# A change to a kernel

A Trainium2 kernel in Tile for eight cores. Each change is traced through the code before it is run; then its result is given, and at the end why.

## The inputs

From the reference program:

~~~python
kernel_name = 'mk_sandwich_d1_jaxref_r8_98fb61'
~~~

The reference program's inputs, by name, type and shape, before any split over the cores:

~~~text
L0_attn_x: bfloat16 [1, 2048, 128]
L0_attn_W_hg: bfloat16 [256, 128]
L0_attn_W_out: bfloat16 [128, 128]
L0_ffn_wqkv: bfloat16 [2, 128, 1536]
L0_ffn_q_scale: bfloat16 [2, 64]
L0_ffn_k_scale: bfloat16 [2, 64]
L0_ffn_wo: bfloat16 [2, 512, 128]
L0_ffn_ln_g: bfloat16 [2, 128]
L0_ffn_ln_b: bfloat16 [2, 128]
L0_ffn_w1: bfloat16 [2, 128, 682]
L0_ffn_b1: bfloat16 [2, 682]
L0_ffn_w2: bfloat16 [2, 341, 128]
L0_ffn_b2: bfloat16 [2, 128]
~~~

## The kernel

This version passes the check below.

~~~python
import numpy as np
import ml_dtypes
import concourse.bass as bass
from concourse import mybir
BF = mybir.dt.bfloat16
F32 = mybir.dt.float32
ACT = mybir.ActivationFunctionType
ALU = mybir.AluOpType
AX = mybir.AxisListType
GROUPS = [list(range(8))]
T = 384
OFF = 100
Q0 = 64
W = T - Q0
def input_shard_spec():
    return {}
def _tables():
    e = np.arange(32) * 2.0
    inv = 1.0 / 10000.0 ** (e / 64.0)
    t = np.arange(T, dtype=np.float64)
    f = inv[:, None] * t[None, :]
    base = (e + 0.4 * 64) / (1.4 * 64)
    sc = base[:, None] ** ((t - T // 2) / 32.0)[None, :]
    planes = (8.0 * np.cos(f) * sc, 8.0 * np.sin(f) * sc, np.cos(f) / sc, np.sin(f) / sc)
    tab = np.stack([np.concatenate([m] * 4, 0) for m in planes], 1)
    return tab.astype(ml_dtypes.bfloat16)
def _masks():
    kk = np.arange(128)[:, None]
    i = np.arange(64)[None, :]
    band = (kk - 64 <= i) & (kk >= i)
    m = np.zeros((2, 128, 2, 64))
    for r in range(2):
        for w in (1, 2):
            ok = band.copy()
            if r == 0:
                qpos, kpos = 64 * w + i, 64 * (w - 1) + kk
                ok &= (kpos >= OFF) | (qpos < OFF)
            m[r, :, w - 1, :] = np.where(ok, 0.0, -30000.0)
    g = np.where(band, 0.0, -30000.0)
    return m, g
def kernel(tc, ins, outs):
    nc = tc.nc
    out = outs[0]
    x = ins["L0_attn_x"]
    V, S, G, PE, SP = nc.vector, nc.scalar, nc.gpsimd, nc.tensor, nc.sync
    tab_d = nc.inline_tensor(_tables(), name="rope_tab")
    mdyn, mgen = _masks()
    cst = np.zeros((128, 776), np.float32)
    cst[:, 0:128] = np.eye(128)
    cst[:, 128:256] = np.eye(128) - 1.0 / 128
    cst[:, 256:448] = np.concatenate([mgen] * 3, 1)
    for h in range(4):
        cst[32 * h : 32 * h + 32, 448 + h] = 1.0
    cst[:, 452] = 1.0 / 128
    cst[:, 456:520] = 1.0
    for h in range(4):
        cst[h, 520 + 32 * h : 520 + 32 * h + 32] = 1.0
        cst[4 + h, 648 + 32 * h : 648 + 32 * h + 32] = 1.0
    cst_d = nc.inline_tensor(cst.astype(ml_dtypes.bfloat16), name="cst")
    per = np.zeros((2, 128, 130), np.float32)
    per[:, :, 0:128] = mdyn.reshape(2, 128, 128)
    per[1, :, 128] = 1.0
    per[0, OFF:, 129] = 1.0
    per[1, :, 129] = 1.0
    per_d = nc.inline_tensor(per.astype(ml_dtypes.bfloat16), name="percore")
    idf_d = nc.inline_tensor(np.eye(128, dtype=np.float32), name="idf")
    with (
        tc.sbuf_pool(name="c", bufs=1) as cp,
        tc.sbuf_pool(name="w", bufs=2) as wp,
        tc.psum_pool(name="px", bufs=1) as pxp,
        tc.psum_pool(name="pb", bufs=2) as pbp,
        tc.psum_pool(name="ps", bufs=3) as psp,
    ):
        def ps(shape, dt=F32):
            return psp.tile(shape, dt, name="ps", tag="ps")
        def big():
            return pbp.tile([128, 2, 512], F32, name="big", tag="big")
        pid = SP.partition_id()
        g0 = nc.s_assert_within(pid * 252 + (1948 - 2048 * ((pid + 7) // 8)), 0, 1948, skip_runtime_bounds_check_because="pid is in 0..7")
        g1 = nc.s_assert_within(pid * 252, 0, 1764, skip_runtime_bounds_check_because="pid is in 0..7")
        first = nc.s_assert_within((pid + 7) // 8, 0, 1, skip_runtime_bounds_check_because="pid is in 0..7")
        xt = cp.tile([128, 3, 128], BF, name="xt")
        SP.dma_start(out=xt[:, 1:3, :], in_=x[0, bass.ds(g1 + 28, 256), :].rearrange("(n p) d -> p n d", p=128))
        SP.dma_start(out=xt[0:OFF, 0, :], in_=x[0, bass.ds(g0, OFF), :])
        SP.dma_start(out=xt[OFF:128, 0, :], in_=x[0, bass.ds(g1, 28), :])
        pc = cp.tile([128, 130], BF, name="pc")
        SP.dma_start(out=pc[:], in_=per_d[bass.ds(first, 1), :, :].rearrange("o p c -> p (o c)"))
        nz = pc[:, 128:129]
        xr = cp.tile([128, 2, 128], BF, name="xr")
        SP.dma_start(out=xr[:], in_=x[0, bass.ds(g1 + 28, 256), :].rearrange("(p n) d -> p n d", n=2))
        cs = cp.tile([128, 776], BF, name="cs")
        whg_n = cp.tile([128, 2, 128], BF, name="whg_n")
        raw = cp.tile([2, 128], BF, name="raw")
        rows = cp.tile([2, 4 * 128], BF, name="rows")
        rows2 = cp.tile([2, 2 * 128 + 682], BF, name="rows2")
        wout_n = cp.tile([128, 128], BF, name="wout_n")
        tab = cp.tile([128, 4, T], BF, name="tab")
        wqkv = cp.tile([128, 2, 1536], BF, name="wqkv")
        wo = cp.tile([128, 2, 4, 128], BF, name="wo")
        w1 = cp.tile([128, 2, 682], BF, name="w1")
        w2 = cp.tile([128, 2, 3, 128], BF, name="w2")
        b2r = cp.tile([1, 2, 128], BF, name="b2r")
        idf = cp.tile([128, 128], F32, name="idf")
        S.dma_start(out=cs[:], in_=cst_d[:, :])
        S.dma_start(out=whg_n[:], in_=ins["L0_attn_W_hg"].rearrange("(c p) d -> p c d", p=128))
        S.dma_start(out=raw[:, 0:64], in_=ins["L0_ffn_q_scale"][:, :])
        S.dma_start(out=raw[:, 64:128], in_=ins["L0_ffn_k_scale"][:, :])
        S.dma_start(out=tab[:, 2:4, :], in_=tab_d[:, 2:4, :])
        G.dma_start(out=rows2[:, 0:128], in_=ins["L0_ffn_ln_g"][:, :])
        G.dma_start(out=rows2[:, 128:256], in_=ins["L0_ffn_ln_b"][:, :])
        G.dma_start(out=rows2[:, 256:938], in_=ins["L0_ffn_b1"][:, :])
        SP.dma_start(out=tab[:, 0:2, :], in_=tab_d[:, 0:2, :])
        SP.dma_start(out=wqkv[:, 0, :], in_=ins["L0_ffn_wqkv"][0, :, :])
        SP.dma_start(out=wout_n[:], in_=ins["L0_attn_W_out"][:, :])
        SP.dma_start(out=w1[:], in_=ins["L0_ffn_w1"].rearrange("l p c -> p l c"))
        SP.dma_start(out=wqkv[:, 1, :], in_=ins["L0_ffn_wqkv"][1, :, :])
        for l in range(2):
            SP.dma_start(out=wo[:, l, :, :], in_=ins["L0_ffn_wo"][l, :, :].rearrange("(c p) d -> p c d", p=128))
        for l in range(2):
            SP.dma_start(out=w2[:, l, 0:2, :], in_=ins["L0_ffn_w2"][l, 0:256, :].rearrange("(c p) d -> p c d", p=128))
        SP.dma_start(out=w2[0:85, :, 2, :], in_=ins["L0_ffn_w2"][:, 256:341, :].rearrange("l p d -> p l d"))
        SP.dma_start(out=b2r[:], in_=ins["L0_ffn_b2"][:, :].rearrange("(o l) d -> o l d", o=1))
        SP.dma_start(out=idf[:], in_=idf_d[:, :])
        ident = cs[:, 0:128]
        cmat = cs[:, 128:256]
        sel4 = cs[:, 448:452]
        invn = cs[:, 452:453]
        ones64 = cs[:, 456:520]
        hsq, hsk = cs[0:8, 520:648], cs[0:8, 648:776]
        eps = cp.tile([128, 1], F32, name="eps")
        onesr = cp.tile([1, W], BF, name="onesr")
        hs = cp.tile([128, T], BF, name="hs")
        h2 = cp.tile([128, T], BF, name="h2")
        sq2 = cp.tile([128, T], BF, name="sq2")
        zer = cp.tile([128, T], BF, name="zer")
        sts = cp.tile([128, 8], F32, name="sts")
        nzf = cp.tile([128, 1], F32, name="nzf")
        msk = cp.tile([128, 5, 64], BF, name="msk")
        sqs = {(g, s): cp.tile([128, 2, T], BF, name=f"sq{g}{s}") for g in range(2) for s in range(2)}
        qk = {(g, s): cp.tile([128, 2, T], BF, name=f"qk{g}{s}") for g in range(2) for s in range(2)}
        X = pxp.tile([128, 512], F32, name="X")
        ldall = cp.tile([128, 2, 4, W], F32, name="ldall")
        chk = cp.tile([128, 2, 20], F32, name="chk")
        XA = cp.tile([128, W], F32, name="XA")
        fin = cp.tile([128, 3, 128], BF, name="fin")
        okf = cp.tile([128, 40], BF, name="okf")
        ch2 = cp.tile([128, 40], F32, name="ch2")
        oki = cp.tile([1, 1], mybir.dt.int32, name="oki")
        st = cp.tile([128, 3, 6], F32, name="stf")
        WARM = T + 8
        def warm(k, start=False):
            for _ in range(k):
                PE.matmul(X[:, WARM:512], lhsT=zer[:, 0:128], rhs=zer[:, 0 : 512 - WARM], start=start, stop=True, skip_group_check=True)
        def warm2(t, k):
            for _ in range(k):
                PE.matmul(t[:, 0:256], lhsT=zer[:, 0:128], rhs=zer[:, 0:256], start=True, stop=True, skip_group_check=True)
        SET6 = "natural_log_exp_and_others"
        ENG = mybir.EngineType
        def tcols(n):
            return slice(0, 128) if n == 0 else slice(127 + n, T, 2)
        def accum(cols, lhsT, rhs, start=False, stop=False):
            for p in range(2):
                c = slice(cols.start + p, cols.stop + p, cols.step)
                PE.matmul(X[64 * p : 64 * p + 64, c], lhsT=lhsT[:, 64 * p : 64 * p + 64], rhs=rhs, start=start, stop=stop, skip_group_check=True)
        def ln_exp(dst, src, n, scale=1.0, bias=None):
            t = wp.tile([128, 24], F32, name="lnt")
            if bias is None:
                S.activation(out=t[:, 0:n], in_=src, func=ACT.Ln, scale=scale)
            else:
                S.activation(out=t[:, 0:n], in_=src, func=ACT.Ln, scale=scale, bias=bias)
            S.activation(out=dst, in_=t[:, 0:n], func=ACT.Exp, scale=-0.5)
        def ln_stats(srcs):
            st = wp.tile([128, 3, 6], F32, name="st")
            mv = wp.tile([128, 3, 2], F32, name="mv")
            for n in (1, 2, 0):
                V.bn_stats(out=st[:, n, :], in_=srcs(n))
            for n in (1, 2, 0):
                V.bn_aggr(out=mv[:, n, :], in_=st[:, n, :])
            r = wp.tile([128, 3], F32, name="r")
            ln_exp(r[:], mv[:, :, 1], 3, bias=eps[:])
            return mv, r
        with tc.manual_schedule(engines={ENG.Activation, ENG.DVE, ENG.PE, ENG.Pool}):
            S.preload_act_table_set(SET6)
            V.memset(zer[:], 0.0)
            V.memset(eps[:], 1e-5)
            V.memset(onesr[:], 1.0)
            V.memset(sq2[:, 0:64], 0.0)
            for g in range(2):
                V.memset(sqs[g, 0][:, :, 0:64], 0.0)
            V.memset(sts[:, 0:1], 0.0)
            V.memset(X[:, 0:1], 0.0)
            vpid = V.partition_id()
            every = cp.tile([128, 8, 2], F32, name="every")
            exchange = tc.collective(replica_groups=GROUPS, shared_outs=[every[:]], sems=1)
            cc = exchange.__enter__()
            warm(24, True)
            for s in range(2):
                G.tensor_copy(
                    out=rows[:, 256 * s : 256 * s + 256].rearrange("l (a h e) -> l a h e", a=2, h=4),
                    in_=raw[:, 64 * s : 64 * s + 64].rearrange("l (a e) -> l a e", a=2).unsqueeze(2).to_broadcast([2, 2, 4, 32]),
                )
            whg = cp.tile([128, 2, 128], BF, name="whg")
            pt = ps([128, 2, 128], BF)
            for c in range(2):
                PE.transpose(pt[:, c, :], whg_n[:, c, :], ident)
            V.tensor_copy(out=whg[:], in_=pt[:])
            warm(12, True)
            mv, r = ln_stats(lambda n: xt[:, n, :])
            S.preload_act_table_set("sigmoid_and_others")
            xn = cp.tile([128, 3, 128], BF, name="xn")
            pt = ps([128, T], BF)
            for n in (1, 2, 0):
                V.tensor_scalar(out=xn[:, n, :], in0=xt[:, n, :], scalar1=mv[:, n, 0:1], scalar2=r[:, n : n + 1], op0=ALU.subtract, op1=ALU.mult)
                PE.transpose(pt[:, 128 * n : 128 * n + 128], xn[:, n, :], ident)
            xnT = cp.tile([128, T], BF, name="xnT")
            V.tensor_copy(out=xnT[:], in_=pt[:])
            ph = big()
            PE.matmul(ph[:, 0, 0:T], lhsT=whg[:, 0, :], rhs=xnT[:], start=True, stop=True)
            PE.matmul(ph[:, 1, 0:T], lhsT=whg[:, 1, :], rhs=xnT[:], start=True, stop=True)
            vecf = cp.tile([128, 2, 12], F32, name="vecf")
            pvec = ps([128, 4, 2], BF)
            for j in range(4):
                PE.transpose(pvec[:, j, :], rows[:, 128 * j : 128 * j + 128], ident[0:2, 0:2])
            V.tensor_copy(out=vecf[:, :, 0:4].rearrange("p l j -> p j l"), in_=pvec[:])
            TA = cp.tile([128, 2, 2, 2, 2, T], BF, name="TA")
            def tables(E, l, s):
                E.tensor_scalar(out=TA[:, l, s, 0, :, :], in0=tab[:, 2 * s : 2 * s + 2, :], scalar1=vecf[:, l, 2 * s : 2 * s + 1], scalar2=None, op0=ALU.mult)
                E.tensor_scalar(out=TA[:, l, s, 1, 0, :], in0=tab[:, 2 * s + 1, :], scalar1=vecf[:, l, 2 * s + 1 : 2 * s + 2], scalar2=-1.0, op0=ALU.mult, op1=ALU.mult)
                E.tensor_scalar(out=TA[:, l, s, 1, 1, :], in0=tab[:, 2 * s, :], scalar1=vecf[:, l, 2 * s + 1 : 2 * s + 2], scalar2=None, op0=ALU.mult)
            wsp = cp.tile([128, 2, 2, 2, 2, 128], BF, name="wsp")
            def split_w(l):
                src = wqkv[:, l, 0:1024].rearrange("p (s h a e) -> p s h a e", s=4, h=4, a=2)
                for a in range(2):
                    G.tensor_copy(
                        out=wsp[:, l, :, :, a, :].rearrange("p s g (h e) -> p (s g) h e", h=4),
                        in_=src[:, :, :, a, :],
                    )
            split_w(0)
            sh = cp.tile([128, T], BF, name="sh")
            sg = cp.tile([128, T], BF, name="sg")
            at = cp.tile([128, T], F32, name="at")
            ga = cp.tile([128, T], BF, name="ga")
            gb = cp.tile([128, T], BF, name="gb")
            bt = cp.tile([128, T], BF, name="bt")
            H = cp.tile([128, 253], F32, name="H")
            hl = cp.tile([128, T], BF, name="hl")
            junk = cp.tile([128, 252], F32, name="junk")
            def sig(a, b):
                S.activation(out=sh[:, a:b], in_=ph[:, 0, a:b], func=ACT.Sigmoid)
                S.activation(out=sg[:, a:b], in_=ph[:, 1, a:b], func=ACT.Sigmoid)
                S.activation(out=at[:, a:b], in_=ph[:, 1, a:b], func=ACT.Sigmoid, scale=-1.0)
            def gb_(a, b):
                V.tensor_scalar(out=ga[:, a:b], in0=sh[:, a:b], scalar1=0.5, scalar2=None, op0=ALU.min)
                V.scalar_tensor_tensor(out=gb[:, a:b], in0=ph[:, 0, a:b], scalar=0.0, in1=ga[:, a:b], op0=ALU.max, op1=ALU.add)
                V.tensor_tensor(out=bt[:, a:b], in0=gb[:, a:b], in1=sg[:, a:b], op=ALU.mult)
            sig(0, 252)
            gb_(0, 252)
            V.tensor_tensor(out=at[:, OFF : OFF + 1], in0=at[:, OFF : OFF + 1], in1=nz, op=ALU.mult)
            V.tensor_tensor_scan(out=H[:, 0:252], data0=at[:, 0:252], data1=bt[:, 0:252], initial=0.0, op0=ALU.mult, op1=ALU.add)
            V.tensor_scalar(out=junk[:], in0=at[:, 0:252], scalar1=1.0, scalar2=None, op0=ALU.mult, op1=ALU.mult, accum_out=H[:, 252:253])
            (recv,) = cc.sems
            inc = cc.remote_dma_broadcast_einops(every[:], H[:, 251:253], remote_sem=recv, repeat="R p f -> S p R f")
            cc.wait_inc(recv, inc, acquire=[every[:]])
            exchange.__exit__(None, None, None)
            sig(252, T)
            split_w(1)
            w1c = cp.tile([128, 2, 682], BF, name="w1c")
            w1g = cp.tile([128, 2, 682], BF, name="w1g")
            b1e = cp.tile([128, 2, 6], F32, name="b1e")
            lbb = cp.tile([128, 2], BF, name="lbb")
            def ffn_w(E, l):
                E.tensor_scalar(out=w1g[:, l, :], in0=w1[:, l, :], scalar1=vecf[:, l, 4:5], scalar2=None, op0=ALU.mult)
            def ffn_b(l):
                pb = ps([128, 6])
                for g in range(2):
                    for c in range(3):
                        n = 128 if c < 2 else 85
                        o = 341 * g + 128 * c
                        PE.matmul(pb[0:n, 3 * g + c : 3 * g + c + 1], lhsT=w1[:, l, o : o + n], rhs=lbb[:, l : l + 1], start=True, stop=True)
                for c in range(3):
                    n = 128 if c < 2 else 85
                    V.tensor_tensor(out=b1e[0:n, l, c::3], in0=pb[0:n, c::3], in1=vecf[0:n, l, 6 + c :: 3], op=ALU.add)
            def ffn_c(l):
                for a, b in ((0, 341), (341, 682)):
                    pcm = ps([128, 512])
                    PE.matmul(pcm[:, 0 : b - a], lhsT=cmat, rhs=w1g[:, l, a:b], start=True, stop=True)
                    V.tensor_copy(out=w1c[:, l, a:b], in_=pcm[:, 0 : b - a])
            S.preload_act_table_set(SET6)
            S.copy(out=hl[:, 0:252], in_=H[:, 0:252])
            wout = cp.tile([128, 128], BF, name="wout")
            pt = ps([128, 128])
            PE.matmul(pt[:], lhsT=wout_n[:], rhs=cmat, start=True, stop=True)
            S.copy(out=wout[:], in_=pt[:])
            gb_(252, T)
            V.tensor_tensor_scan(out=hl[:, 252:T], data0=at[:, 252:T], data1=bt[:, 252:T], initial=H[:, 251:252], op0=ALU.mult, op1=ALU.add)
            cpr = cp.tile([128, T], BF, name="cpr")
            V.tensor_tensor_scan(out=cpr[:], data0=at[:], data1=zer[:], initial=1.0, op0=ALU.mult, op1=ALU.add)
            pv = ps([128, 8, 2], BF)
            for j in range(2):
                PE.transpose(pv[:, j, :], rows2[:, 128 * j : 128 * j + 128], ident[0:2, 0:2])
            for g in range(2):
                for c in range(3):
                    n = 128 if c < 2 else 85
                    o = 256 + 341 * g + 128 * c
                    PE.transpose(pv[0:n, 2 + 3 * g + c, :], rows2[:, o : o + n], ident[0:2, 0:2])
            V.tensor_copy(out=vecf[:, :, 4:6].rearrange("p l j -> p j l"), in_=pv[:, 0:2, :])
            V.tensor_copy(out=lbb[:], in_=pv[:, 1, :])
            for c in range(3):
                n = 128 if c < 2 else 85
                V.tensor_copy(out=vecf[0:n, :, 6 + c :: 3][:, :, 0:2].rearrange("p l j -> p j l"), in_=pv[0:n, 2 + c :: 3, :][:, 0:2, :])
            warm(16, True)
            po = ps([128, 3, 128])
            for n in range(3):
                PE.matmul(po[:, n, :], lhsT=hl[:, tcols(n)], rhs=wout[:], start=(n == 0), stop=False, skip_group_check=True)
            V.tensor_tensor_scan(out=sts[:, 1:8], data0=every[:, 0:7, 1], data1=every[:, 0:7, 0], initial=0.0, op0=ALU.mult, op1=ALU.add)
            woutc = cp.tile([128, 128], BF, name="woutc")
            carry = cp.tile([128, 1], F32, name="carry")
            V.tensor_copy(out=carry[:], in_=sts[:, bass.ds(vpid, 1)])
            V.tensor_scalar(out=woutc[:], in0=wout[:], scalar1=carry[:], scalar2=None, op0=ALU.mult)
            for n in range(3):
                PE.matmul(po[:, n, :], lhsT=cpr[:, tcols(n)], rhs=woutc[:], start=False, stop=(n == 2), skip_group_check=True)
            ffn_w(G, 0)
            tables(G, 1, 1)
            tables(V, 0, 1)
            tables(V, 0, 0)
            warm(38, True)
            qb = cp.tile([128, 3], F32, name="qb")
            scr = cp.tile([128, 3, 128], BF, name="scr")
            for n in range(3):
                S.activation(out=scr[:, n, :], in_=po[:, n, :], func=ACT.Square, accum_out=qb[:, n : n + 1])
            rb = cp.tile([128, 3], F32, name="rb")
            ln_exp(rb[:], qb[:], 3, scale=1.0 / 128, bias=eps[:])
            x1 = cp.tile([128, 3, 128], F32, name="x1")
            for n in (1, 2, 0):
                V.scalar_tensor_tensor(out=x1[:, n, :], in0=po[:, n, :], scalar=rb[:, n : n + 1], in1=xt[:, 0, :] if n == 0 else xr[:, n - 1, :], op0=ALU.mult, op1=ALU.add)
            mv, r = ln_stats(lambda n: x1[:, n, :])
            V.tensor_copy(out=nzf[:], in_=nz)
            V.tensor_copy(out=msk[:, 0:2, :], in_=pc[:, 0:128].rearrange("p (w q) -> p w q", q=64))
            V.tensor_copy(out=msk[:, 2:5, :], in_=cs[:, 256:448].rearrange("p (w q) -> p w q", q=64))
            y = cp.tile([128, 3, 128], BF, name="y")
            warm(6, True)
            for i, n in enumerate((1, 2, 0)):
                V.tensor_scalar(out=y[:, n, :], in0=x1[:, n, :], scalar1=mv[:, n, 0:1], scalar2=r[:, n : n + 1], op0=ALU.subtract, op1=ALU.mult)
            def shifted(dst, lo):
                S.copy(out=dst[:, lo:T], in_=X[:, lo:T])
                S.activation(out=dst[64:128, OFF : OFF + 1], in_=X[64:128, OFF : OFF + 1], func=ACT.Copy, scale=nzf[64:128, :])
            def layer(l, exact):
                K0 = 64 * l
                pj, ab, sums, ssp, tps = {}, {}, {}, {}, {}
                def lo_(s):
                    return Q0 if s == 0 else K0
                def proj(g, s):
                    pj[g, s] = big()
                    for a in range(2):
                        PE.matmul(pj[g, s][:, a, lo_(s) : T], lhsT=wsp[:, l, s, g, a, :], rhs=hs[:, lo_(s) : T], start=True, stop=True)
                def evac(g, s):
                    ab[g, s] = wp.tile([128, 2, T], BF, name="ab", bufs=4)
                    if (g, s) == (0, 1):
                        for a in range(2):
                            S.copy(out=ab[g, s][:, a, lo_(s) : T], in_=pj[g, s][:, a, lo_(s) : T])
                    else:
                        S.copy(out=ab[g, s][:, :, lo_(s) : T], in_=pj[g, s][:, :, lo_(s) : T])
                def square(E, g, s):
                    d = sqs[g, s][:, :, lo_(s) : T]
                    if E is S:
                        S.activation(out=d, in_=ab[g, s][:, :, lo_(s) : T], func=ACT.Square)
                    else:
                        E.tensor_tensor(out=d, in0=ab[g, s][:, :, lo_(s) : T], in1=ab[g, s][:, :, lo_(s) : T], op=ALU.mult)
                def ssq(g, s):
                    if s == 1:
                        ssp[g] = ps([128, 3, 8])
                    for n in range(3):
                        for a in range(2):
                            PE.matmul(ssp[g][:, n, 4 * s : 4 * s + 4], lhsT=sqs[g, s][:, a, 128 * n : 128 * n + 128], rhs=sel4, start=(a == 0), stop=(a == 1), skip_group_check=True)
                def prods(g, s, mid=None):
                    lo = lo_(s)
                    tps[g, s] = []
                    for a in range(2):
                        t = wp.tile([128, 2, T], BF, name=f"tp{a}")
                        V.tensor_tensor(out=t[:, :, lo:T], in0=ab[g, s][:, a, lo:T].unsqueeze(1).to_broadcast([128, 2, T - lo]), in1=TA[:, l, s, a, :, lo:T], op=ALU.mult)
                        if a == 0 and mid is not None:
                            mid()
                        tps[g, s].append(t)
                def add(E, g, s):
                    lo = lo_(s)
                    sums[g, s] = wp.tile([128, 2, T], BF, name=f"sm{g}{s}", bufs=1)
                    E.tensor_tensor(out=sums[g, s][:, :, lo:T], in0=tps[g, s][0][:, :, lo:T], in1=tps[g, s][1][:, :, lo:T], op=ALU.add)
                rns, rTs, prts, pbs = {}, {}, {}, {}
                def norm1(g):
                    ss = wp.tile([128, 24], F32, name="ss")
                    V.tensor_scalar(out=ss[:], in0=ssp[g][:].rearrange("p n h -> p (n h)"), scalar1=1e-24, scalar2=None, op0=ALU.max)
                    rns[g] = wp.tile([128, 3, 8], BF, name="rn")
                    ln_exp(rns[g][:].rearrange("p n h -> p (n h)"), ss[:], 24)
                def norm2a(g):
                    prt = ps([8, T], BF)
                    for n in range(3):
                        PE.transpose(prt[:, 128 * n : 128 * n + 128], rns[g][:, n, :], ident)
                    prts[g] = prt
                def norm2b(g):
                    rTs[g] = wp.tile([8, T], BF, name="rT")
                    V.tensor_copy(out=rTs[g][:], in_=prts[g][:])
                def norm3a(g, s):
                    lo = lo_(s)
                    pbs[g, s] = ps([128, T])
                    PE.matmul(pbs[g, s][:, lo:T], lhsT=hsq if s == 0 else hsk, rhs=rTs[g][:, lo:T], start=True, stop=True)
                def norm3b(g, s):
                    lo = lo_(s)
                    V.tensor_tensor(out=qk[g, s][:, :, lo:T], in0=pbs[g, s][:, lo:T].unsqueeze(1).to_broadcast([128, 2, T - lo]), in1=sums[g, s][:, :, lo:T], op=ALU.mult)
                va = wp.tile([128, 3, 512], BF, name="va")
                vb = wp.tile([128, 2, 512], BF, name="vb")
                pvs = {}
                def vproj(ns):
                    pvs[ns] = big()
                    for i, n in enumerate(ns):
                        PE.matmul(pvs[ns][:, i, :], lhsT=hs[:, 128 * n : 128 * n + 128], rhs=wqkv[:, l, 1024:1536], start=True, stop=True)
                def vcopy(ns):
                    S.copy(out=va[:, ns[0] : ns[-1] + 1, :], in_=pvs[ns][:, 0 : len(ns), :])
                pT = wp.tile([128, 8, W], BF, name="pT")
                oT = wp.tile([128, 4, W], BF, name="oT")
                pxs = {}
                def masks(c):
                    pxs[c] = big()
                    for i in range(2):
                        PE.matmul(pxs[c][:, i, 0:W], lhsT=ident, rhs=msk[:].rearrange("p w q -> p (w q)"), start=True, stop=False, skip_group_check=True)
                def rowmax(c):
                    g, j = c // 2, c % 2
                    for i in range(2):
                        p = 64 * j + 32 * i
                        nm = wp.tile([128, 5], BF, name="nm")
                        V.memset(nm[:], 0.0)
                        for ws in ((1, 2, 3, 4), (5,)):
                            pm = ps([64, 4, 128])
                            for k, w in enumerate(ws):
                                PE.matmul(pm[:, k, :], lhsT=msk[:, w - 1, :], rhs=ident, start=(k == 0), stop=False, skip_group_check=True)
                            for k, w in enumerate(ws):
                                for a in range(2):
                                    PE.matmul(pm[:, k, :], lhsT=qk[g, 0][p : p + 32, a, 64 * w : 64 * (w + 1)], rhs=qk[g, 1][p : p + 32, a, 64 * (w - 1) : 64 * (w + 1)], start=False, stop=(k == len(ws) - 1 and a == 1), skip_group_check=True, tile_position=(p, 0))
                            V.tensor_reduce(out=nm[0:64, ws[0] - 1 : ws[-1]], in_=pm[:, 0 : len(ws), :], axis=AX.X, op=ALU.max, negate=True)
                        for w in range(1, 6):
                            PE.matmul(pxs[c][:, i, 64 * (w - 1) : 64 * w], lhsT=nm[:, w - 1 : w].to_broadcast([128, 128]), rhs=ident[:, 0:64], start=False, stop=False, skip_group_check=True)
                def sims(c):
                    g, j = c // 2, c % 2
                    px = pxs[c]
                    if exact:
                        rowmax(c)
                    for w in range(1, 6):
                        for a in range(2):
                            for i in range(2):
                                p = 64 * j + 32 * i
                                PE.matmul(px[:, i, 64 * (w - 1) : 64 * w], lhsT=qk[g, 1][p : p + 32, a, 64 * (w - 1) : 64 * (w + 1)], rhs=qk[g, 0][p : p + 32, a, 64 * w : 64 * (w + 1)], start=False, stop=(w == 5 and a == 1), skip_group_check=True, tile_position=(p, 0))
                    S.activation(out=pT[:, 2 * c : 2 * c + 2, :], in_=px[:, :, 0:W], func=ACT.Exp)
                pos = {}
                def attn_mm(c):
                    den, num = pos[c] = ps([128, W]), ps([128, W])
                    for i in range(2):
                        h = 2 * c + i
                        PE.matmul(den[64 * i : 64 * i + 64, :], lhsT=ones64, rhs=pT[:, h, :], start=True, stop=True, skip_group_check=True)
                    for w in (1, 3, 5, 2, 4):
                        for i in range(2):
                            h = 2 * c + i
                            vv = va[:, (w - 1) // 2, :] if w % 2 else vb[:, w // 2 - 1, :]
                            PE.matmul(num[64 * i : 64 * i + 64, 64 * (w - 1) : 64 * w], lhsT=vv[:, 64 * h : 64 * h + 64], rhs=pT[:, h, 64 * (w - 1) : 64 * w], start=True, stop=True, skip_group_check=True)
                def attn_norm(c):
                    den, num = pos[c]
                    ld = ldall[:, l, c, :]
                    S.activation(out=ld, in_=den[:], func=ACT.Ln)
                    rc = wp.tile([128, W], BF, name="rc")
                    S.activation(out=rc[:], in_=ld, func=ACT.Exp, scale=-1.0)
                    V.tensor_tensor(out=oT[:, c, :], in0=num[:], in1=rc[:], op=ALU.mult)
                def wo_mm(c):
                    accum(slice(Q0, T), wo[:, l, c, :], oT[:, c, :], stop=(c == 3))
                jk = ps([128, 512])
                warm2(jk, 6 if l == 0 else 4)
                shifted(hs, K0)
                proj(0, 1)
                proj(0, 0)
                evac(0, 1)
                evac(0, 0)
                prods(0, 1)
                add(G, 0, 1)
                proj(1, 1)
                warm(8)
                square(S, 0, 1)
                square(V, 0, 0)
                evac(1, 1)
                ssq(0, 1)
                ssq(0, 0)
                prods(0, 0)
                add(G, 0, 0)
                norm1(0)
                proj(1, 0)
                evac(1, 0)
                prods(1, 1)
                add(G, 1, 1)
                warm(10)
                norm2a(0)
                vproj((0, 1))
                norm2b(0)
                norm3a(0, 1)
                norm3a(0, 0)
                warm(5)
                square(S, 1, 1)
                square(S, 1, 0)
                vcopy((0, 1))
                prods(1, 0)
                vproj((2,))
                vcopy((2,))
                SP.dma_start(out=vb[0:64, :, :], in_=va[64:128, 0:2, :])
                SP.dma_start(out=vb[64:128, :, :], in_=va[0:64, 1:3, :])
                ssq(1, 1)
                ssq(1, 0)
                warm(8)
                norm3b(0, 1)
                norm1(1)
                norm3b(0, 0)
                add(V, 1, 0)
                norm2a(1)
                masks(0)
                norm2b(1)
                sims(0)
                norm3a(1, 1)
                norm3b(1, 1)
                norm3a(1, 0)
                norm3b(1, 0)
                masks(1)
                sims(1)
                masks(2)
                warm(4)
                attn_mm(0)
                masks(3)
                attn_norm(0)
                sims(2)
                sims(3)
                warm(6)
                attn_mm(1)
                attn_norm(1)
                warm(8)
                attn_mm(2)
                attn_norm(2)
                warm(6)
                attn_mm(3)
                attn_norm(3)
                if not exact:
                    SP.dma_start(
                        out=chk[:, l, :],
                        in_=ldall[0:128:64, l, :, :].rearrange("s c q -> s (c q)").rearrange("s (x f) -> s x f", f=20),
                    )
                warm(6)
                if l == 0 and not exact:
                    tables(G, 1, 0)
                    ffn_w(G, 1)
                for c in range(4):
                    wo_mm(c)
                shifted(h2, Q0)
                if not exact:
                    ffn_b(l)
                    ffn_c(l)
                jk = ps([128, 512])
                warm2(jk, 1)
                if l == 1:
                    for p in range(2):
                        V.tensor_copy(out=XA[64 * p : 64 * p + 64, :], in_=X[64 * p : 64 * p + 64, Q0 + p : T + p])
                pc_ = ps([128, T])
                PE.matmul(pc_[:, Q0:T], lhsT=cmat, rhs=h2[:, Q0:T], start=True, stop=True)
                S.activation(out=sq2[:, Q0:T], in_=pc_[:, Q0:T], func=ACT.Square)
                warm2(jk, 3)
                pv = ps([128, 3])
                for n in range(3):
                    PE.matmul(pv[:, n : n + 1], lhsT=sq2[:, 128 * n : 128 * n + 128], rhs=invn, start=True, stop=True)
                r2 = wp.tile([128, 3], BF, name="r2")
                ln_exp(r2[:], pv[:], 3, bias=eps[:])
                S.preload_act_table_set("gelu_and_others")
                pb = ps([128, T])
                for n in range(3):
                    a = Q0 if n == 0 else 0
                    PE.matmul(pb[:, 128 * n + a : 128 * n + 128], lhsT=r2[:, n : n + 1].to_broadcast([128, 128]), rhs=ident[:, a:128], start=True, stop=True, skip_group_check=True)
                warm2(jk, 2)
                hn = wp.tile([128, W], BF, name="hn")
                V.tensor_tensor(out=hn[:], in0=pb[:, Q0:T], in1=h2[:, Q0:T], op=ALU.mult)
                hg = wp.tile([128, 3, W], BF, name="hg")
                pas = []
                for c in range(3):
                    n = 128 if c < 2 else 85
                    if c % 2 == 0:
                        t = big()
                    pg, pa = ps([128, W])[0:n, :], t[0:n, c % 2, 0:W]
                    PE.matmul(pg, lhsT=w1c[:, l, 341 + 128 * c : 341 + 128 * c + n], rhs=hn[:], start=True, stop=True)
                    PE.matmul(pa, lhsT=w1c[:, l, 128 * c : 128 * c + n], rhs=hn[:], start=True, stop=True)
                    pas.append((n, pg, pa))
                check = l == 1 and not exact
                if check:
                    chf = chk[:].rearrange("p l f -> p (l f)")
                    V.tensor_tensor(out=ch2[:], in0=chf, in1=chf, op=ALU.mult)
                    V.tensor_scalar(out=okf[:], in0=ch2[:], scalar1=41.0 * 41.0, scalar2=None, op0=ALU.is_le)
                    pk = ps([1, 40])
                    PE.matmul(pk[:], lhsT=ones64[:, 0:1], rhs=okf[:], start=True, stop=True)
                for c, (n, pg, pa) in enumerate(pas):
                    gg = wp.tile([128, W], BF, name="gg", bufs=3)
                    S.activation(out=gg[0:n, :], in_=pg, func=ACT.Gelu, bias=b1e[0:n, l, 3 + c : 4 + c])
                    V.scalar_tensor_tensor(out=hg[0:n, c, :], in0=pa, scalar=b1e[0:n, l, c : c + 1], in1=gg[0:n, :], op0=ALU.add, op1=ALU.mult)
                if check:
                    V.tensor_reduce(out=oki[:], in_=pk[:], axis=AX.X, op=ALU.min)
                S.preload_act_table_set(SET6)
                if l == 0:
                    accum(slice(Q0, T), b2r[:, l, :], onesr[:])
                    warm(6)
                    for c in range(3):
                        n = 128 if c < 2 else 85
                        accum(slice(Q0, T), w2[0:n, l, c, :], hg[0:n, c, :], stop=(c == 2))
                return hg
            def fcols(n):
                return slice(96 - Q0, 128 - Q0) if n == 0 else slice(127 + n - Q0, W, 2)
            spans = ((1, 0), (2, 0), (0, 96))
            def network(exact):
                for i, n in enumerate((1, 2, 0)):
                    accum(tcols(n), y[:, n, :], ident, start=(i == 0), stop=(i == 2))
                for l in range(2):
                    hg = layer(l, exact)
                for n, p0 in spans:
                    pf = pfs[n][p0:128, :]
                    PE.matmul(pf, lhsT=XA[:, fcols(n)], rhs=idf[:], start=(n == 1), stop=False, skip_group_check=True)
                    PE.matmul(pf, lhsT=onesr[:, 0 : 128 - p0], rhs=b2r[:, 1, :], start=False, stop=False, skip_group_check=True)
                for c in range(3):
                    k = 128 if c < 2 else 85
                    for n, p0 in spans:
                        PE.matmul(pfs[n][p0:128, :], lhsT=hg[0:k, c, fcols(n)], rhs=w2[0:k, 1, c, :], start=False, stop=(c == 2), skip_group_check=True)
            pfs = {n: X[:, 128 * n : 128 * n + 128] for n in range(3)}
            mv = cp.tile([128, 3, 2], F32, name="mvf")
            r = cp.tile([128, 3], F32, name="rf")
            fo = cp.tile([128, 3, 128], F32, name="fo")
            t0 = cp.tile([128, 1], F32, name="t0")
            finx = cp.tile([128, 3, 128], BF, name="finx")
            def stats(n, p0):
                V.bn_stats(out=st[p0:128, n, :], in_=pfs[n][p0:128, :])
                V.bn_aggr(out=mv[p0:128, n, :], in_=st[p0:128, n, :])
            def apply(dst, n, p0):
                V.tensor_scalar(out=fo[p0:128, n, :], in0=pfs[n][p0:128, :], scalar1=mv[p0:128, n, 0:1], scalar2=r[p0:128, n : n + 1], op0=ALU.subtract, op1=ALU.mult)
                V.tensor_tensor(out=dst[p0:128, n, :], in0=fo[p0:128, n, :], in1=x1[p0:128, n, :], op=ALU.add)
            def final_stats():
                stats(1, 0)
                stats(2, 0)
                ln_exp(r[:, 1:3], mv[:, 1:3, 1], 2, bias=eps[:])
                stats(0, 96)
                S.activation(out=t0[96:128, :], in_=mv[96:128, 0, 1:2], func=ACT.Ln, bias=eps[96:128, :])
                S.activation(out=r[96:128, 0:1], in_=t0[96:128, :], func=ACT.Exp, scale=-0.5)
            network(False)
            final_stats()
            okv = nc.values_load(oki[:], min_val=0, max_val=128, skip_runtime_bounds_check_because="a count of 128 rows")
            apply(fin, 1, 0)
            apply(fin, 2, 0)
            apply(fin, 0, 96)
            with tc.If(okv < 128):
                network(True)
                final_stats()
                apply(finx, 1, 0)
                apply(finx, 2, 0)
                apply(finx, 0, 96)
                G.tensor_copy(out=fin[:, 1:3, :], in_=finx[:, 1:3, :])
                G.tensor_copy(out=fin[96:128, 0, :], in_=finx[96:128, 0, :])
            allf = cp.tile([128, 8, 256], BF, name="allf")
            with tc.collective(replica_groups=GROUPS, shared_outs=[allf[:]], sems=1) as cc:
                (recv,) = cc.sems
                inc = cc.remote_dma_broadcast_einops(allf[:], fin[:, 1:3, :].rearrange("p n d -> p (n d)"), remote_sem=recv, repeat="R p f -> S p R f")
                cc.wait_inc(recv, inc, acquire=[allf[:]])
            o2 = out[0, :, :]
            SP.dma_start(out=o2[0:28, :], in_=fin[OFF:128, 0, :])
            SP.dma_start(out=o2[28:284, :].rearrange("(p j) d -> p (j d)", j=2), in_=fin[:, 1:3, :].rearrange("p n d -> p (n d)"))
            body = o2[284:2048, :].rearrange("(r p j) d -> p r (j d)", p=126, j=2)
            SP.dma_start(out=body[:, 0:4, :], in_=allf[2:128, 1:5, :])
            S.dma_start(out=body[:, 4:7, :], in_=allf[2:128, 5:8, :])
~~~

## The check

Each version is built for the chip and then run in the instruction-level simulator with its race detector on. The run must end, and the outputs must be finite and agree with the reference within bounds. A version can fail by a data race, a semaphore race, a deadlock, NaN or inf, wrong values, a read of memory that it has not written, or a refusal by the build. The simulator fills memory that was never written with NaN and refuses most reads of bytes that still belong to an earlier tile. Tile gives a tile its slot at its first write; tiles of one tag take their slots in the order in which the code first writes them, while other ready work may be reordered; a deadlock over slots is found when the kernel is built.

## Change 1, to the kernel above

~~~diff
--- before.py
+++ after.py
@@ -114,13 +114,6 @@
         SP.dma_start(out=wout_n[:], in_=ins["L0_attn_W_out"][:, :])
         SP.dma_start(out=w1[:], in_=ins["L0_ffn_w1"].rearrange("l p c -> p l c"))
         SP.dma_start(out=wqkv[:, 1, :], in_=ins["L0_ffn_wqkv"][1, :, :])
-        for l in range(2):
-            SP.dma_start(out=wo[:, l, :, :], in_=ins["L0_ffn_wo"][l, :, :].rearrange("(c p) d -> p c d", p=128))
-        for l in range(2):
-            SP.dma_start(out=w2[:, l, 0:2, :], in_=ins["L0_ffn_w2"][l, 0:256, :].rearrange("(c p) d -> p c d", p=128))
-        SP.dma_start(out=w2[0:85, :, 2, :], in_=ins["L0_ffn_w2"][:, 256:341, :].rearrange("l p d -> p l d"))
-        SP.dma_start(out=b2r[:], in_=ins["L0_ffn_b2"][:, :].rearrange("(o l) d -> o l d", o=1))
-        SP.dma_start(out=idf[:], in_=idf_d[:, :])
         ident = cs[:, 0:128]
         cmat = cs[:, 128:256]
         sel4 = cs[:, 448:452]
@@ -134,6 +127,7 @@
         sq2 = cp.tile([128, T], BF, name="sq2")
         zer = cp.tile([128, T], BF, name="zer")
         sts = cp.tile([128, 8], F32, name="sts")
+        mk = cp.tile([128, 1], F32, name="mk")
         nzf = cp.tile([128, 1], F32, name="nzf")
         msk = cp.tile([128, 5, 64], BF, name="msk")
         sqs = {(g, s): cp.tile([128, 2, T], BF, name=f"sq{g}{s}") for g in range(2) for s in range(2)}
@@ -242,9 +236,9 @@
             ga = cp.tile([128, T], BF, name="ga")
             gb = cp.tile([128, T], BF, name="gb")
             bt = cp.tile([128, T], BF, name="bt")
-            H = cp.tile([128, 253], F32, name="H")
+            HP = cp.tile([128, 252, 2], F32, name="HP")
+            cpr = cp.tile([128, T], BF, name="cpr")
             hl = cp.tile([128, T], BF, name="hl")
-            junk = cp.tile([128, 252], F32, name="junk")
             def sig(a, b):
                 S.activation(out=sh[:, a:b], in_=ph[:, 0, a:b], func=ACT.Sigmoid)
                 S.activation(out=sg[:, a:b], in_=ph[:, 1, a:b], func=ACT.Sigmoid)
@@ -256,12 +250,20 @@
             sig(0, 252)
             gb_(0, 252)
             V.tensor_tensor(out=at[:, OFF : OFF + 1], in0=at[:, OFF : OFF + 1], in1=nz, op=ALU.mult)
-            V.tensor_tensor_scan(out=H[:, 0:252], data0=at[:, 0:252], data1=bt[:, 0:252], initial=0.0, op0=ALU.mult, op1=ALU.add)
-            V.tensor_scalar(out=junk[:], in0=at[:, 0:252], scalar1=1.0, scalar2=None, op0=ALU.mult, op1=ALU.mult, accum_out=H[:, 252:253])
+            V.tensor_tensor_scan(out=HP[:, :, 0], data0=at[:, 0:252], data1=bt[:, 0:252], initial=0.0, op0=ALU.mult, op1=ALU.add)
+            V.tensor_tensor_scan(out=HP[:, :, 1], data0=at[:, 0:252], data1=zer[:, 0:252], initial=1.0, op0=ALU.mult, op1=ALU.add)
             (recv,) = cc.sems
-            inc = cc.remote_dma_broadcast_einops(every[:], H[:, 251:253], remote_sem=recv, repeat="R p f -> S p R f")
+            inc = cc.remote_dma_broadcast_einops(every[:], HP[:, 251, :], remote_sem=recv, repeat="R p f -> S p R f")
             cc.wait_inc(recv, inc, acquire=[every[:]])
             exchange.__exit__(None, None, None)
+            G.memset(wo[0:1, 0, 0, 0:1], 0.0)
+            for l in range(2):
+                SP.dma_start(out=wo[:, l, :, :], in_=ins["L0_ffn_wo"][l, :, :].rearrange("(c p) d -> p c d", p=128))
+            for l in range(2):
+                SP.dma_start(out=w2[:, l, 0:2, :], in_=ins["L0_ffn_w2"][l, 0:256, :].rearrange("(c p) d -> p c d", p=128))
+            SP.dma_start(out=w2[0:85, :, 2, :], in_=ins["L0_ffn_w2"][:, 256:341, :].rearrange("l p d -> p l d"))
+            SP.dma_start(out=b2r[:], in_=ins["L0_ffn_b2"][:, :].rearrange("(o l) d -> o l d", o=1))
+            SP.dma_start(out=idf[:], in_=idf_d[:, :])
             sig(252, T)
             split_w(1)
             w1c = cp.tile([128, 2, 682], BF, name="w1c")
@@ -286,15 +288,15 @@
                     PE.matmul(pcm[:, 0 : b - a], lhsT=cmat, rhs=w1g[:, l, a:b], start=True, stop=True)
                     V.tensor_copy(out=w1c[:, l, a:b], in_=pcm[:, 0 : b - a])
             S.preload_act_table_set(SET6)
-            S.copy(out=hl[:, 0:252], in_=H[:, 0:252])
+            S.copy(out=hl[:, 0:252], in_=HP[:, :, 0])
+            S.copy(out=cpr[:, 0:252], in_=HP[:, :, 1])
             wout = cp.tile([128, 128], BF, name="wout")
             pt = ps([128, 128])
             PE.matmul(pt[:], lhsT=wout_n[:], rhs=cmat, start=True, stop=True)
             S.copy(out=wout[:], in_=pt[:])
             gb_(252, T)
-            V.tensor_tensor_scan(out=hl[:, 252:T], data0=at[:, 252:T], data1=bt[:, 252:T], initial=H[:, 251:252], op0=ALU.mult, op1=ALU.add)
-            cpr = cp.tile([128, T], BF, name="cpr")
-            V.tensor_tensor_scan(out=cpr[:], data0=at[:], data1=zer[:], initial=1.0, op0=ALU.mult, op1=ALU.add)
+            V.tensor_tensor_scan(out=hl[:, 252:T], data0=at[:, 252:T], data1=bt[:, 252:T], initial=HP[:, 251, 0:1], op0=ALU.mult, op1=ALU.add)
+            V.tensor_tensor_scan(out=cpr[:, 252:T], data0=at[:, 252:T], data1=zer[:, 252:T], initial=HP[:, 251, 1:2], op0=ALU.mult, op1=ALU.add)
             pv = ps([128, 8, 2], BF)
             for j in range(2):
                 PE.transpose(pv[:, j, :], rows2[:, 128 * j : 128 * j + 128], ident[0:2, 0:2])
@@ -303,47 +305,64 @@
                     n = 128 if c < 2 else 85
                     o = 256 + 341 * g + 128 * c
                     PE.transpose(pv[0:n, 2 + 3 * g + c, :], rows2[:, o : o + n], ident[0:2, 0:2])
+            warm(16, True)
+            po0, po1 = ps([128, 1, 128]), ps([128, 2, 128])
+            po = lambda n: po0[:, 0, :] if n == 0 else po1[:, n - 1, :]
+            for n in range(3):
+                PE.matmul(po(n), lhsT=hl[:, tcols(n)], rhs=wout[:], start=(n < 2), stop=False, skip_group_check=True)
+            nm = cp.tile([128, 3], F32, name="nm")
+            xc = cp.tile([128, 3, 128], F32, name="xc")
+            scr = cp.tile([128, 3, 128], BF, name="scr")
+            xin = lambda n: xt[:, 0, :] if n == 0 else xr[:, n - 1, :]
+            for n in range(3):
+                S.activation(out=scr[:, n, :], in_=xin(n), func=ACT.Copy, scale=-1.0 / 128, accum_out=nm[:, n : n + 1])
+            for n in range(3):
+                S.activation(out=xc[:, n, :], in_=xin(n), func=ACT.Identity, bias=nm[:, n : n + 1])
+            V.tensor_tensor_scan(out=sts[:, 1:8], data0=every[:, 0:7, 1], data1=every[:, 0:7, 0], initial=0.0, op0=ALU.mult, op1=ALU.add)
+            woutc = cp.tile([128, 128], BF, name="woutc")
+            V.tensor_scalar(out=woutc[:], in0=wout[:], scalar1=sts[:, bass.ds(vpid, 1)], scalar2=None, op0=ALU.mult)
+            for n in range(3):
+                PE.matmul(po(n), lhsT=cpr[:, tcols(n)], rhs=woutc[:], start=False, stop=(n != 1), skip_group_check=True)
             V.tensor_copy(out=vecf[:, :, 4:6].rearrange("p l j -> p j l"), in_=pv[:, 0:2, :])
             V.tensor_copy(out=lbb[:], in_=pv[:, 1, :])
             for c in range(3):
                 n = 128 if c < 2 else 85
                 V.tensor_copy(out=vecf[0:n, :, 6 + c :: 3][:, :, 0:2].rearrange("p l j -> p j l"), in_=pv[0:n, 2 + c :: 3, :][:, 0:2, :])
-            warm(16, True)
-            po = ps([128, 3, 128])
-            for n in range(3):
-                PE.matmul(po[:, n, :], lhsT=hl[:, tcols(n)], rhs=wout[:], start=(n == 0), stop=False, skip_group_check=True)
-            V.tensor_tensor_scan(out=sts[:, 1:8], data0=every[:, 0:7, 1], data1=every[:, 0:7, 0], initial=0.0, op0=ALU.mult, op1=ALU.add)
-            woutc = cp.tile([128, 128], BF, name="woutc")
-            carry = cp.tile([128, 1], F32, name="carry")
-            V.tensor_copy(out=carry[:], in_=sts[:, bass.ds(vpid, 1)])
-            V.tensor_scalar(out=woutc[:], in0=wout[:], scalar1=carry[:], scalar2=None, op0=ALU.mult)
-            for n in range(3):
-                PE.matmul(po[:, n, :], lhsT=cpr[:, tcols(n)], rhs=woutc[:], start=False, stop=(n == 2), skip_group_check=True)
             ffn_w(G, 0)
             tables(G, 1, 1)
+            qb = cp.tile([128, 3, 2], F32, name="qb")
+            rb = cp.tile([128, 3], F32, name="rb")
+            qx = cp.tile([128, 3], F32, name="qx")
+            st0 = cp.tile([128, 6], F32, name="st0")
+            r = cp.tile([128, 3], F32, name="r")
+            x1 = cp.tile([128, 3, 128], F32, name="x1")
+            x1c = cp.tile([128, 3, 128], F32, name="x1c")
+            y = cp.tile([128, 3, 128], BF, name="y")
+            V.bn_stats(out=st0[:], in_=po(0))
+            V.bn_aggr(out=qb[:, 0, :], in_=st0[:])
             tables(V, 0, 1)
-            tables(V, 0, 0)
             warm(38, True)
-            qb = cp.tile([128, 3], F32, name="qb")
-            scr = cp.tile([128, 3, 128], BF, name="scr")
-            for n in range(3):
-                S.activation(out=scr[:, n, :], in_=po[:, n, :], func=ACT.Square, accum_out=qb[:, n : n + 1])
-            rb = cp.tile([128, 3], F32, name="rb")
-            ln_exp(rb[:], qb[:], 3, scale=1.0 / 128, bias=eps[:])
-            x1 = cp.tile([128, 3, 128], F32, name="x1")
+            rt = 128.0**-0.5
+            for n in (1, 2):
+                S.activation(out=scr[:, n, :], in_=po(n), func=ACT.Square, scale=rt, accum_out=qb[:, n, 1:2])
+            ln_exp(rb[:], qb[:, :, 1], 3, bias=eps[:])
             for n in (1, 2, 0):
-                V.scalar_tensor_tensor(out=x1[:, n, :], in0=po[:, n, :], scalar=rb[:, n : n + 1], in1=xt[:, 0, :] if n == 0 else xr[:, n - 1, :], op0=ALU.mult, op1=ALU.add)
-            mv, r = ln_stats(lambda n: x1[:, n, :])
+                V.scalar_tensor_tensor(out=x1c[:, n, :], in0=po(n), scalar=rb[:, n : n + 1], in1=xc[:, n, :], op0=ALU.mult, op1=ALU.add)
+                S.activation(out=scr[:, n, :], in_=x1c[:, n, :], func=ACT.Square, scale=rt, accum_out=qx[:, n : n + 1])
+            ln_exp(r[:], qx[:], 3, bias=eps[:])
             V.tensor_copy(out=nzf[:], in_=nz)
             V.tensor_copy(out=msk[:, 0:2, :], in_=pc[:, 0:128].rearrange("p (w q) -> p w q", q=64))
             V.tensor_copy(out=msk[:, 2:5, :], in_=cs[:, 256:448].rearrange("p (w q) -> p w q", q=64))
-            y = cp.tile([128, 3, 128], BF, name="y")
+            V.tensor_copy(out=mk[:], in_=pc[:, 129:130])
             warm(6, True)
-            for i, n in enumerate((1, 2, 0)):
-                V.tensor_scalar(out=y[:, n, :], in0=x1[:, n, :], scalar1=mv[:, n, 0:1], scalar2=r[:, n : n + 1], op0=ALU.subtract, op1=ALU.mult)
-            def shifted(dst, lo):
+            V.tensor_scalar(out=y[:, 1, :], in0=x1c[:, 1, :], scalar1=r[:, 1:2], scalar2=None, op0=ALU.mult)
+            S.activation(out=y[:, 2, :], in_=x1c[:, 2, :], func=ACT.Copy, scale=r[:, 2:3])
+            V.tensor_scalar(out=y[:, 0, :], in0=x1c[:, 0, :], scalar1=r[:, 0:1], scalar2=mk[:], op0=ALU.mult, op1=ALU.mult)
+            tables(V, 0, 0)
+            def shifted(dst, lo, fix):
                 S.copy(out=dst[:, lo:T], in_=X[:, lo:T])
-                S.activation(out=dst[64:128, OFF : OFF + 1], in_=X[64:128, OFF : OFF + 1], func=ACT.Copy, scale=nzf[64:128, :])
+                if fix:
+                    S.activation(out=dst[64:128, OFF : OFF + 1], in_=X[64:128, OFF : OFF + 1], func=ACT.Copy, scale=nzf[64:128, :])
             def layer(l, exact):
                 K0 = 64 * l
                 pj, ab, sums, ssp, tps = {}, {}, {}, {}, {}
@@ -471,7 +490,7 @@
                     accum(slice(Q0, T), wo[:, l, c, :], oT[:, c, :], stop=(c == 3))
                 jk = ps([128, 512])
                 warm2(jk, 6 if l == 0 else 4)
-                shifted(hs, K0)
+                shifted(hs, K0, l > 0)
                 proj(0, 1)
                 proj(0, 0)
                 evac(0, 1)
@@ -546,12 +565,15 @@
                         in_=ldall[0:128:64, l, :, :].rearrange("s c q -> s (c q)").rearrange("s (x f) -> s x f", f=20),
                     )
                 warm(6)
+                if l == 1 and not exact:
+                    for n in range(3):
+                        G.tensor_scalar(out=x1[:, n, :], in0=x1c[:, n, :], scalar1=nm[:, n : n + 1], scalar2=None, op0=ALU.subtract)
                 if l == 0 and not exact:
                     tables(G, 1, 0)
                     ffn_w(G, 1)
                 for c in range(4):
                     wo_mm(c)
-                shifted(h2, Q0)
+                shifted(h2, Q0, l > 0)
                 if not exact:
                     ffn_b(l)
                     ffn_c(l)
~~~

### Trace

1. Hunks in order.
 - h1: the SP loads of `wo`, `w2`, `b2r`, `idf` leave the head of the kernel.
 - h2: new `mk` [128,1] F32.
 - h3: `H`, `junk` go; `HP` [128,252,2] F32 arrives, and `cpr` is allocated earlier.
 - h4: a second scan replaces the accumulating product; the broadcast reads `HP[:, 251, :]`; a one-element Pool memset of `wo` precedes the moved loads.
 - h5: `cpr` is filled by a copy (0:252) and a scan (252:T).
 - h6: `po` splits into `po0`, `po1` (tag ps); `nm`, `xc`, `x1c`, `qx`, `st0` are new; `carry` goes; the statistics are rewritten; `y[:, 0, :]` is masked by `mk`; `tables(V, 0, 0)` moves later; `shifted` gains `fix`.
 - h7, h8: `fix` is `l > 0`; Pool builds `x1` in layer 1.

2. The moved loads. The first readers are `wo_mm` (`wo`), `accum(..., b2r...)`, `w2` in layer 0's FFN, and `idf` in `network`; all are traced after the loads. `G.memset(wo[0:1, 0, 0, 0:1], 0.0)` overlaps the l=0 DMA, so that DMA waits for Pool. Could this close a cycle? Pool before the memset needs, among other things, `raw` (ACT queue), `wqkv[:, 0, :]` for `split_w(0)`, whose load is traced ahead on SP, and V's scans of `HP` for the broadcast. Nothing that Pool needs before the memset depends on a moved load, so no cycle appears.

3. `HP`. Scan one writes (i,0) for i=0..251 from 0.0; scan two writes (i,1) with `data1=zer`, initial 1.0: at0, at0·at1, ..., the product of all 252. So `HP[:, 251, :]` is (state, product), the same pair as the old `H[:, 251:253]`, in a [128,2] shape that fits `every` [128,8,2]. `zer` was set by `V.memset(zer[:], 0.0)`. No later line writes `HP`, so the outgoing DMA cannot be overwritten.

4. `cpr` and `hl`. ACT copies columns 0:252; V scans 252:384 from `HP[:, 251, 1:2]` and `HP[:, 251, 0:1]`. Together they cover 384 columns once, with `at[:, 252:T]` written by `sig(252, T)`. The continuation starts from the product in fp32, as the single scan did.

5. PSUM slots. Tag ps has three: whg's pt, xn's pt, pvec, wout's pt, pv, po0, po1, then `jk`. pv takes the slot of xn's pt (read by `xnT`), po0 that of pvec (read by `vecf`), po1 that of wout's pt (read by `S.copy(out=wout[:]...)`). All those reads are traced earlier. `jk` needs pv, whose V copies now sit behind `woutc`. Does V then wait on something PE does after `jk`? V waits on `every` and `wout`, neither of which depends on `jk`. The banks total 1 + 4 + 3 = 8.

6. Accumulation flags. n=0 starts bank po0; n=1 starts bank po1; n=2 has start=False in po1 at disjoint columns. The Trainium skill's PSUM page says the first start clears the whole bank's bits and a later flagless write overwrites where the bit is clear. So n=2 overwrites. The `cpr` pass has start=False for all three and adds. Stops fall on n=0 and n=2, the last of each bank.

7. `woutc` now takes `scalar1=sts[:, bass.ds(vpid, 1)]`, a pointer scalar at a register-held column. The old code read this same access pattern as a tensor input of `tensor_copy`. Is it legal as a scalar? The shape is [128,1], F32, in SBUF, and `vpid` is V's own register. The Trainium skill allows a [P,1] operand but does not say whether its address may sit in a register. No printed rule refuses it; it remains the least certain operand. The values are those of `carry`.

8. Statistics. `wout` is multiplied by `cmat`, so rows of `po` have zero mean across d. For n=0, `bn_aggr` gives (mean, var) and `qb[:, 0, 1]` is the mean square. For n=1,2, Square with scale 128^-0.5 sums to the mean square in `qb[:, n, 1:2]`. `ln_exp` reads only `qb[:, :, 1]`, three written elements, now with scale 1 instead of 1/128 on a raw sum. Consistent.

9. Centring. Copy at scale -1/128 accumulates to `nm` = -mean(x); the skill's activation page says fp32 results are accumulated, so the bf16 `scr` does not matter. Identity with bias `nm` gives `xc`. Then `x1c = po*rb + xc` is x1 less its mean, as `po` has mean zero. `qx` is its variance, `r` the inverse root, and y = x1c·r equals the old value. Copy, Identity and Square need to be in the active set; the skill lists copy and identity as fillers of every set, and Square, Ln, Exp were used under SET6 already.

10. `x1` is now written only by Pool: `x1c - nm` = x1c + mean. It happens in layer 1 of `network(False)`, before `apply` and before the `If`, so both paths read it written. Operands lie in SBUF, legal for Pool. In `layer`, does `nm` mean the new tile? Only `rowmax`, a nested function, assigns its own `nm`; `layer` sees the outer one. The two tiles lie in different pools, cp and wp.

11. The mask. On core 0, `first`=0, so `mk` is 0 for rows below 100 and 1 above; elsewhere it is 1. Layer 0, core 0: X[64:128,100] holds y of token 99, now 0, so `hs` without the fix equals the old scaled value. On other cores `nzf` is 1 and the fix was an identity.

12. `h2` in layer 0 also lacks the fix: is token 99 still 0 after `wo_mm`? Its causal band keys are tokens 35..99; `hs` for tokens up to 99 is 0 in both lane halves, so their v is 0 and the attention output is 0. X stays 0 and `h2` matches. After the FFN, b2 makes token 99 nonzero, but layer 1 has fix True.

13. Do zero tokens make NaN? ssq = 0 is clamped to 1e-24, giving about 1e12, times sums of 0 gives 0. Columns 0:64 of q already met this through the zeroed `sqs[g, 0]`. The denominator counts exp(0) for allowed keys, so Ln is finite and below 41. `ln_exp` in the FFN has eps.

14. Moved `tables(V, 0, 0)` writes TA[0,0] ahead of `prods(0, 0)` on V. `mk` is copied before `y[:, 0, :]` reads it; both pointer scalars there are F32, so they share one dtype, as one instruction requires. Net SBUF growth is about 3 KiB per partition, with the large tiles summing far below 208 KiB.

15. Weighing: the algebra, slots and first writes all close. The riskiest new access is the register-addressed scalar of `woutc`; its value is settled by the scan that writes `sts[:, 1:8]` and the memset of column 0, and its legality is not contradicted by any printed line. The next is the dropped fix for `h2`, closed by the zero v of tokens up to 99. A pass is forecast, with a build refusal as the main alternative.

Verdict before the run: it passes the check (chance of passing: 82 in 100).

### Result

The version passed the check.

## Why change 1 passed

A near version read memory that it had not written, or went out of bounds:

~~~text
concourse.bass_interp.WorkerFailure: Worker process crashed during simulation: 4 (exit code 1), 8 (exit code 1)
Worker 4 raised RuntimeError: Attempt to read data for sbuf tensor vecf_258 (id: 56) accessed memory that's uninitialized
(The other workers' errors are in this exception's `raised`, and on stderr.)
~~~

From that version to this one:

~~~diff
--- before.py
+++ after.py
@@ -324,6 +324,4 @@
             for n in range(3):
                 PE.matmul(po(n), lhsT=cpr[:, tcols(n)], rhs=woutc[:], start=False, stop=(n != 1), skip_group_check=True)
-            ffn_w(G, 0)
-            tables(G, 1, 1)
             V.tensor_copy(out=vecf[:, :, 4:6].rearrange("p l j -> p j l"), in_=pv[:, 0:2, :])
             V.tensor_copy(out=lbb[:], in_=pv[:, 1, :])
@@ -331,4 +329,6 @@
                 n = 128 if c < 2 else 85
                 V.tensor_copy(out=vecf[0:n, :, 6 + c :: 3][:, :, 0:2].rearrange("p l j -> p j l"), in_=pv[0:n, 2 + c :: 3, :][:, 0:2, :])
+            ffn_w(G, 0)
+            tables(G, 1, 1)
             qb = cp.tile([128, 3, 2], F32, name="qb")
             rb = cp.tile([128, 3], F32, name="rb")
~~~

The change moves the copies out of `pv` below the `po` matmuls, next to their first Pool reader. That is where it could most easily have broken. `ffn_w(G, 0)` takes `scalar1=vecf[:, l, 4:5]`, and only `V.tensor_copy(out=vecf[:, :, 4:6].rearrange("p l j -> p j l"), in_=pv[:, 0:2, :])` writes that column. In this version that copy is written before `ffn_w(G, 0)`, so the read has an earlier write to wait for.

In the near version the two Pool calls stand just above the copies. The copy then follows the read in code order, so it can only wait for the read and cannot feed it. The message names `vecf_258` as uninitialized in worker 4. It does not name the reading instruction, but only the order of these two calls and the copies differs from the version that passed, and `tables(G, 1, 1)` reads columns 2 and 3 of `vecf`, which the earlier copy into `vecf[:, :, 0:4]` had filled. That leaves `ffn_w(G, 0)`.

The deciding rule comes from the code's order together with Tile's tracking by access history: a read is ordered only after writes that the code has already made. The kernel before the change was protected because these copies stood ahead of `warm(16, True)` and the `po` matmuls, and so ahead of `ffn_w(G, 0)`. What a chip would do with the near version is not run.

The trace in hindsight. The forecast was right, but no step made the check that decides it. Step 5 notes that pv's "V copies now sit behind `woutc`" and tests that only for a slot cycle. It does not ask whether `ffn_w(G, 0)` still follows the write of `vecf[:, :, 4:6]`. Step 15's claim that "first writes all close" therefore lacks support on this point, though it is true.

Recounted: 1 + 4 + 3 = 8 PSUM banks, and the new tiles with the wider `qb`, less `H`, `junk` and `carry`, add 5164 − 2024 = 3140 bytes, about 3 KiB.

The result settles step 7's doubt for the build and the simulator: the scalar at `sts[:, bass.ds(vpid, 1)]` is accepted. It also fits step 12's zero at token 99. The chip was not run.

To carry over. When a change moves the copies that fill part of a shared tile such as `vecf`, list the later readers column by column and check that each still stands after its write in the code. Tile orders a read only after writes already made.
